# A change to a kernel

A Trainium2 kernel in raw Bass. Each change is traced through the code before it is run; then its result is given, and at the end why.

## The inputs

From the reference program:

~~~python
kernel_name = 'mk_adj_resnorm_d1_adj_r2_9b4b28'
_drawn_inputs = setup_inputs
def setup_inputs(seed: int=0):
    np.random.seed(seed)
    _w = jnp.asarray
    def _rec_inputs():
        import jax
        import jax.numpy as jnp
        _gk = jax.random.key(seed)
        x = -0.0005207 + 1.001 * jax.random.normal(jax.random.fold_in(_gk, 1), (4096, 128), jnp.float32)
        _a = jax.random.bernoulli(jax.random.fold_in(_gk, 2), 0.000976562, (4096, 4096))
        _a = jnp.logical_or(_a, jnp.eye(4096, dtype=bool))
        _af = _a.astype(jnp.float32)
        _af = _af * jax.random.uniform(jax.random.fold_in(_gk, 3), (4096, 4096), jnp.float32, 0.05, 1)
        adj = _af
        return (x, adj)
    x, adj = _rec_inputs()
    def _L0_gnn_setup():
        import jax, jax.numpy as jnp
        import numpy as np
        N, IN_DIM, HID = (4096, 128, 128)
        def _gcn_layer(x, adj, W, b):
            d_inv_sqrt = (jnp.sum(adj, axis=1) + 1e-09) ** (-0.5)
            msg = d_inv_sqrt[:, None] * adj * d_inv_sqrt[None, :] @ x
            return jax.nn.relu(msg @ W + b)
        key = jax.random.key(seed)
        ks = jax.random.split(key, 9)
        feature_x = jax.random.normal(ks[0], (N, IN_DIM), dtype=jnp.float32)
        spatial_x = jax.random.normal(ks[1], (N, IN_DIM), dtype=jnp.float32)
        adj = jax.random.uniform(ks[2], (N, N), dtype=jnp.float32)
        s_in = 1.0 / np.sqrt(IN_DIM)
        s_hid = 1.0 / np.sqrt(2 * HID)
        W_f = jax.random.uniform(ks[3], (IN_DIM, HID), dtype=jnp.float32, minval=-s_in, maxval=s_in)
        b_f = jax.random.uniform(ks[4], (HID,), dtype=jnp.float32, minval=-s_in, maxval=s_in)
        W_s = jax.random.uniform(ks[5], (IN_DIM, HID), dtype=jnp.float32, minval=-s_in, maxval=s_in)
        b_s = jax.random.uniform(ks[6], (HID,), dtype=jnp.float32, minval=-s_in, maxval=s_in)
        W_att = jax.random.uniform(ks[7], (2 * HID, 1), dtype=jnp.float32, minval=-s_hid, maxval=s_hid)
        b_att = jax.random.uniform(ks[8], (1,), dtype=jnp.float32, minval=-s_hid, maxval=s_hid)
        return {'feature_x': feature_x, 'spatial_x': spatial_x, 'adj': adj, 'W_f': W_f, 'b_f': b_f, 'W_s': W_s, 'b_s': b_s, 'W_att': W_att, 'b_att': b_att}
    _L0_gnn_all = _L0_gnn_setup()
    _L0_gnn_in = {k: v for k, v in _L0_gnn_all.items() if k in ('spatial_x', 'W_f', 'b_f', 'W_s', 'b_s', 'W_att', 'b_att')}
    del _L0_gnn_all
    return {'x': x, 'adj': adj, 'L0_gnn_spatial_x': _L0_gnn_in['spatial_x'], 'L0_gnn_W_f': _L0_gnn_in['W_f'], 'L0_gnn_b_f': _L0_gnn_in['b_f'], 'L0_gnn_W_s': _L0_gnn_in['W_s'], 'L0_gnn_b_s': _L0_gnn_in['b_s'], 'L0_gnn_W_att': _L0_gnn_in['W_att'], 'L0_gnn_b_att': _L0_gnn_in['b_att']}
def setup_inputs(seed=0):
    import zlib
    import numpy as np
    out = dict(_drawn_inputs(seed))
    spreads = {}
    factors = {'L0_gnn_b_f': 3.271, 'L0_gnn_b_s': 2.998, 'L0_gnn_W_att': 5.685}
    for name, (base, spread) in spreads.items():
        noise = np.random.default_rng([zlib.crc32(name.encode()), seed]).standard_normal(out[name].shape)
        drawn = base * np.exp(spread * noise) if base else spread * noise
        out[name] = jnp.asarray(drawn.astype(out[name].dtype))
    for name, factor in factors.items():
        out[name] = (out[name] * factor).astype(out[name].dtype)
    return out
~~~

## The kernel

This version passes the check below.

~~~python
from contextlib import ExitStack
import concourse.bass as bass
from concourse import mybir
ALU = mybir.AluOpType
ACT = mybir.ActivationFunctionType
AX = mybir.AxisListType
F32 = mybir.dt.float32
F32R = mybir.dt.float32r
P = 128
IB = 512
GT = 4
RAWS = 3
SPLITS = 3
NATS = 3
YRING = 8
ROWS = 12
def plan(T):
    G = T // GT
    runs, items = [], []
    def spread(gs, tiles):
        new = [len(runs) + i for i in range(len(gs))]
        runs.extend((g, tiles, i) for i, g in enumerate(gs))
        items.extend([(e, t) for e in new] for t in tiles)
    def column(gs, tiles):
        new = [len(runs) + i for i in range(len(gs))]
        runs.extend((g, tiles, i % 4) for i, g in enumerate(gs))
        blocks = [(e, t) for e in new for t in tiles]
        items.extend(blocks[i:i + 4] for i in range(0, len(blocks), 4))
    low_gs, high_gs = list(range(4)), list(range(4, G))
    for tiles in ([0, 1], [2, 3]):
        spread(low_gs, tiles)
        column(high_gs, tiles)
    for s in range(1, G - 2):
        tiles = list(range(s * GT, (s + 1) * GT))
        if s <= 2:
            spread(low_gs, tiles)
            column(high_gs, tiles)
        else:
            column(low_gs + high_gs, tiles)
    first = len(runs)
    s6, s7 = list(range((G - 2) * GT, (G - 1) * GT)), list(range((G - 1) * GT, T))
    runs.extend((g, s6 + s7, g % 3) for g in range(G))
    order = [(0, s6), (1, s6), (0, s7), (1, s7)] + [(g, s) for g in range(2, G) for s in (s6, s7)]
    items.extend([(first + g, t) for t in s] for g, s in order)
    return runs, items
def build(nc, At, adj, xs_in, W_f, W_s, b_f, b_s, W_att, b_att, out):
    N = adj.shape[0]
    F = W_f.shape[0]
    H = W_f.shape[1]
    H2 = 2 * H
    T = N // P
    G = T // GT
    assert F == P and H == P and T % GT == 0 and G == 8
    runs, items = plan(T)
    K = len(items)
    FINAL = K - 2 * G
    FIRST_LAST = len(runs) - G
    BLK = GT * IB
    assert K == T * G // GT
    def sweeps(k):
        order, i = [], 0
        while i < GT:
            n = i
            while n < GT and items[k][n][0] == items[k][i][0]:
                n += 1
            order += [(j, half) for half in range(2) for j in range(i, n)]
            i = n
        return order
    done_no, last_signal, end_item = {}, {}, {}
    for k in range(K):
        for j, half in sweeps(k):
            e, t = items[k][j]
            if t == runs[e][1][-1]:
                done_no[e, half] = len(done_no) + 1
                last_signal[k] = ("half", len(done_no))
                end_item[e] = k
        j, half = sweeps(k)[-1]
        e, t = items[k][j]
        if t != runs[e][1][-1]:
            last_signal[k] = ("early", 1 + sum(s == "early" for s, n in last_signal.values()))
    evac_order = sorted(range(len(runs)), key=lambda e: done_no[e, 0])
    evac_no = {e: i for i, e in enumerate(evac_order)}
    ends = [end_item[FIRST_LAST + g] for g in range(G)]
    def same_pair_before(e):
        return max((evac_no[d] for d in range(e) if runs[d][2] == runs[e][2]), default=None)
    def same_group_before(e):
        return max((evac_no[d] for d in range(e) if runs[d][0] == runs[e][0]), default=None)
    STEADY = 12
    halves = {k: [] for k in range(K)}
    for k, r in [(0, 0), (1, 1), (4, 2), (5, 3), (8, 4), (9, 5), (10, 6), (11, 7)]:
        halves[k] = [(r, 0), (r, 1)]
    n, k = 16, STEADY
    while n < 2 * T:
        for _ in range(2 if (k - STEADY) % 3 == 0 else 1):
            if n < 2 * T:
                halves[k].append((n // 2, n % 2))
                n += 1
        k += 1
    def y_position(r):
        whole = next(k for k in range(K) if (r, 1) in halves[k])
        s = r // GT
        if s < 2:
            return whole
        free = (s - 1) * G + 2 + (r % GT if s < G - 1 else 0)
        return max(whole, free)
    y_at = {k: [] for k in range(K)}
    for r in range(T):
        y_at[y_position(r)].append(r)
    H_F, H_S, H_ALL = slice(0, H), slice(H, H2), slice(0, H2)
    DIF = slice(H2, H2 + F)
    L_MIX, L_JOIN, L_NORM = 3, 4, 6
    TAIL = G - 1
    PAIRS = [range(u, u + 2) for u in range((G - 1) * GT, T, 2)]
    def group_at(k, lag):
        return next((g for g in range(G) if FINAL + (ends[g] - FINAL) + lag == k), None)
    At_v = At.rearrange("(k p c) -> k p c", p=P, c=BLK)
    adj_v = adj.rearrange("(r p) (h c) -> r h p c", p=P, h=2)
    adj_q = adj.rearrange("(r p) (q c) -> r q p c", p=P, q=4)
    xs_v = xs_in.rearrange("(m p t f) -> m p t f", p=P, t=GT, f=H2)
    out_v = out.rearrange("(r p) f -> r p f", p=P)
    bf_v = b_f.rearrange("(a h) -> a h", a=1).to_broadcast([P, H])
    bs_v = b_s.rearrange("(a h) -> a h", a=1).to_broadcast([P, H])
    watt_v = W_att.rearrange("h a -> a h").to_broadcast([P, H2])
    batt_v = b_att.rearrange("(a h) -> a h", a=1).to_broadcast([P, 1])
    with ExitStack() as ctx:
        def sb(name, shape, dt=F32):
            return ctx.enter_context(nc.sbuf_tensor(name, shape, dt))
        def ps(name, shape, dt=F32):
            return ctx.enter_context(nc.psum_tensor(name, shape, dt))
        def sem(name):
            return ctx.enter_context(nc.semaphore(name))
        raw = sb("raw", [P, RAWS, BLK])
        nat = sb("nat", [P, NATS, N // 2])
        Ah = sb("Ah", [P, SPLITS, BLK], F32R)
        Al = sb("Al", [P, SPLITS, BLK], F32R)
        acc = sb("acc", [P, G, 2, IB])
        Yh = sb("Yh", [P, YRING, H2], F32R)
        Yl = sb("Yl", [P, YRING, H2], F32R)
        xs = sb("xs", [P, T, H2])
        rs = sb("rs", [P, T, 2])
        rs0 = sb("rs0", [P, 6])
        dg = sb("dg", [P, T])
        D = sb("D", [P, T])
        mhalf = sb("mhalf", [P, GT])
        epsc = sb("epsc", [P, GT])
        Wfs = sb("Wfs", [P, H2])
        bias = sb("bias", [P, H2])
        watt = sb("watt", [P, H2])
        batt = sb("batt", [P, 1])
        fin = sb("fin", [P, ROWS, H2 + F])
        lg = sb("lg", [P, T])
        att = sb("att", [P, T])
        st6 = sb("st6", [P, 6])
        mv = sb("mv", [P, T, 2])
        vare = sb("vare", [P, T])
        rstd = sb("rstd", [P, T])
        shift = sb("shift", [P, T])
        less = sb("less", [P, T])
        zero = sb("zero", [P, GT])
        sums = ps("sums", [P, 4, 2, IB])
        raw_in = [sem(f"raw_in{i}") for i in range(RAWS)]
        raw0_in = [sem(f"raw0_in{i}") for i in range(GT)]
        raw1_in = [sem(f"raw1_in{i}") for i in range(GT)]
        nat_in = [sem(f"nat_in{i}") for i in range(NATS)]
        nat0_in = [sem(f"nat0_in{i}") for i in range(4)]
        x_first = sem("x_first")
        xs_sem = [sem(f"xs_in{i}") for i in range(G)]
        const_in = sem("const_in")
        pool_const = sem("pool_const")
        rs_act = sem("rs_act")
        rs_dve = sem("rs_dve")
        part_ok = sem("part_ok")
        dg_ok = sem("dg_ok")
        D_ok = sem("D_ok")
        Yh_ok = sem("Yh_ok")
        Yl_ok = sem("Yl_ok")
        high_ok = sem("high_ok")
        low_ok = sem("low_ok")
        early_done = sem("early_done")
        half_done = sem("half_done")
        evac_ok = sem("evac_ok")
        w_ok = sem("w_ok")
        z_ok = sem("z_ok")
        relu_ok = sem("relu_ok")
        dif_ok = sem("dif_ok")
        res_ok = sem("res_ok")
        hw_ok = sem("hw_ok")
        logit_ok = sem("logit_ok")
        dlogit_ok = sem("dlogit_ok")
        gate_ok = sem("gate_ok")
        y_ok = sem("y_ok")
        stats_ok = sem("stats_ok")
        aggr_ok = sem("aggr_ok")
        vare_ok = sem("vare_ok")
        rstd_ok = sem("rstd_ok")
        less_ok = sem("less_ok")
        shift_ok = sem("shift_ok")
        norm_ok = sem("norm_ok")
        stored = sem("stored")
        block = ctx.enter_context(nc.Block())
        def item_done(eng, k):
            which, n = last_signal[k]
            eng.wait_ge(half_done if which == "half" else early_done, n)
        def raw_here(eng, k, piece):
            if k == 0:
                eng.wait_ge(raw0_in[piece], 16)
            elif k == 1:
                eng.wait_ge(raw1_in[piece], 16)
            else:
                slot = k % RAWS
                before = 1 if slot < 2 else 0
                eng.wait_ge(raw_in[slot], 16 * (k // RAWS + 1 - before))
        def pieces(k):
            return [(i, i + 1) for i in range(GT)] if k < 2 else [(0, GT)]
        def nat_here(eng, n):
            slot = n % NATS
            before = 1 if slot < 2 else 0
            eng.wait_ge(nat_in[slot], 16 * (n // NATS + 1 - before))
        def rows_summed(eng, n):
            if n < 2:
                eng.wait_ge(rs_act, 1 + n)
                eng.wait_ge(rs_dve, 1 + n)
            else:
                eng.wait_ge(rs_act, n + 1)
        @block.sync
        def _(sp):
            def load_item(k):
                if k >= RAWS:
                    sp.wait_ge(low_ok, GT * (k - RAWS + 1))
                if k < 2:
                    for i in range(GT):
                        sp.dma_start(raw[:, k, i * IB:(i + 1) * IB],
                                     At_v[k, :, i * IB:(i + 1) * IB]).then_inc((raw0_in, raw1_in)[k][i], 16)
                else:
                    sp.dma_start(raw[:, k % RAWS, :], At_v[k]).then_inc(raw_in[k % RAWS], 16)
            def load_half(r, h):
                n = 2 * r + h
                if r == 0:
                    for q in (2 * h, 2 * h + 1):
                        sp.dma_start(nat[:, h, (q % 2) * (N // 4):(q % 2 + 1) * (N // 4)],
                                     adj_q[0, q]).then_inc(nat0_in[q], 16)
                    return
                if n >= NATS:
                    rows_summed(sp, n - NATS)
                sp.dma_start(nat[:, n % NATS, :], adj_v[r, h]).then_inc(nat_in[n % NATS], 16)
            def load_x(m):
                sp.dma_start(xs[:, m * GT:(m + 1) * GT, :], xs_v[m]).then_inc(xs_sem[m], 16)
            for k in range(K):
                for r, h in halves[k]:
                    load_half(r, h)
                if k == 0:
                    sp.dma_start(xs[:, 0:1, :], xs_v[0, :, 0:1, :]).then_inc(x_first, 16)
                if k == 1:
                    sp.dma_start(xs[:, 1:GT, :], xs_v[0, :, 1:GT, :]).then_inc(xs_sem[0], 16)
                load_item(k)
                if k == 6:
                    load_x(1)
                if k % G == G - 1 and k // G + 2 < G:
                    load_x(k // G + 2)
                if k == 3 * G:
                    sp.dma_start(Wfs[:, 0:H], W_f).then_inc(const_in, 16)
                    sp.dma_start(Wfs[:, H:H2], W_s).then_inc(const_in, 16)
                    sp.dma_start(bias[:, 0:H], bf_v).then_inc(const_in, 16)
                    sp.dma_start(bias[:, H:H2], bs_v).then_inc(const_in, 16)
                    sp.dma_start(watt[:, :], watt_v).then_inc(const_in, 16)
                    sp.dma_start(batt[:, :], batt_v).then_inc(const_in, 16)
            for r in range(T):
                sp.wait_ge(norm_ok, r + 1)
                sp.dma_start(out_v[r], xs[:, r, 0:F]).then_inc(stored, 16)
            sp.wait_ge(stored, 16 * T)
        @block.tensor
        def _(pe):
            def block_of(k, j, half):
                e, t = items[k][j]
                g, tiles, pair = runs[e]
                first, last = t == tiles[0], t == tiles[-1]
                to = sums[:, pair, half, :]
                hs = slice(half * H, (half + 1) * H)
                cols = slice(j * IB, (j + 1) * IB)
                high, low = Ah[:, k % SPLITS, cols], Al[:, k % SPLITS, cols]
                pe.matmul(to, Yh[:, t % YRING, hs], high, start=first, stop=False)
                pe.matmul(to, Yl[:, t % YRING, hs], high, start=False, stop=False)
                mm = pe.matmul(to, Yh[:, t % YRING, hs], low, start=False, stop=last)
                if last:
                    mm.then_inc(half_done, 1)
                return mm
            def weigh(g):
                pe.wait_ge(evac_ok, 2 * (evac_no[FIRST_LAST + g] + 1))
                if g >= 1:
                    pe.wait_ge(z_ok, GT * g)
                for q in range(GT):
                    for half in range(2):
                        mm = pe.matmul(sums[:, 3, q // 2, (q % 2) * H2 + half * H:(q % 2) * H2 + (half + 1) * H],
                                       acc[:, g, half, q * P:(q + 1) * P],
                                       Wfs[:, half * H:(half + 1) * H], start=True, stop=True)
                    mm.then_inc(w_ok, 1)
            started = set()
            for k in range(K):
                pe.wait_ge(Yl_ok, max(t for e, t in items[k]) + 1)
                if k == FINAL:
                    pe.wait_ge(const_in, 16 * 6)
                if k >= 2:
                    pe.wait_ge(low_ok, GT * (k + 1))
                for step, (j, half) in enumerate(sweeps(k)):
                    if step == GT and group_at(k, 1) is not None:
                        weigh(group_at(k, 1))
                    if k < 2 and half == 0:
                        pe.wait_ge(low_ok, GT * k + j + 1)
                    e = items[k][j][0]
                    if e not in started:
                        started.add(e)
                        if same_pair_before(e) is not None:
                            pe.wait_ge(evac_ok, 2 * (same_pair_before(e) + 1))
                    mm = block_of(k, j, half)
                if last_signal[k][0] == "early":
                    mm.then_inc(early_done, 1)
            weigh(TAIL)
        @block.vector
        def _(dve):
            def low(k):
                if k >= SPLITS:
                    item_done(dve, k - SPLITS)
                for a, b in pieces(k):
                    raw_here(dve, k, a)
                    dve.wait_ge(high_ok, GT * k + b)
                    dve.tensor_tensor(Al[:, k % SPLITS, a * IB:b * IB], raw[:, k % RAWS, a * IB:b * IB],
                                      Ah[:, k % SPLITS, a * IB:b * IB],
                                      ALU.subtract).then_inc(low_ok, b - a)
                    if k < 2 and a == 0:
                        y_low(k)
            def y_low(r):
                dve.wait_ge(Yh_ok, r + 1)
                dve.wait_ge(D_ok, r + 1)
                if r >= YRING:
                    item_done(dve, 8 * (r // GT - 1) - 1)
                dve.scalar_tensor_tensor(out=Yl[:, r % YRING, :], in0=xs[:, r, :], scalar=D[:, r:r + 1],
                                         in1=Yh[:, r % YRING, :].bitcast(F32), op0=ALU.mult,
                                         op1=ALU.subtract).then_inc(Yl_ok, 1)
            def evacuate(e):
                g, tiles, pair = runs[e]
                for half in range(2):
                    dve.wait_ge(half_done, done_no[e, half])
                    if same_group_before(e) is None:
                        dve.tensor_copy(acc[:, g, half, :], sums[:, pair, half, :]).then_inc(evac_ok, 1)
                    else:
                        dve.wait_ge(evac_ok, 2 * same_group_before(e) + half + 1)
                        dve.tensor_tensor(acc[:, g, half, :], sums[:, pair, half, :], acc[:, g, half, :],
                                          ALU.add).then_inc(evac_ok, 1)
            def affine(r):
                q = r % GT
                dve.wait_ge(w_ok, 2 * (r // 2 + 1))
                if r == 0:
                    dve.wait_ge(const_in, 16 * 6)
                if r >= ROWS:
                    dve.wait_ge(y_ok, r - ROWS + 1)
                dve.scalar_tensor_tensor(out=fin[:, r % ROWS, H_ALL],
                                         in0=sums[:, 3, q // 2, (q % 2) * H2:(q % 2 + 1) * H2],
                                         scalar=D[:, r:r + 1], in1=bias[:, :], op0=ALU.mult,
                                         op1=ALU.add).then_inc(z_ok, 1)
            def tail_logit(r):
                dve.wait_ge(relu_ok, r + 1)
                dve.wait_ge(dif_ok, r + 1)
                dve.wait_ge(res_ok, r + 1)
                dve.scalar_tensor_tensor(out=fin[:, r % ROWS, H_ALL], in0=fin[:, r % ROWS, H_ALL], scalar=0.0,
                                         in1=watt[:, :], op0=ALU.add, op1=ALU.mult,
                                         accum_out=lg[:, r:r + 1]).then_inc(dlogit_ok, 1)
            def join(r):
                dve.wait_ge(gate_ok, r + 1)
                dve.wait_ge(dif_ok, r + 1)
                dve.wait_ge(res_ok, r + 1)
                dve.scalar_tensor_tensor(out=xs[:, r, 0:F], in0=fin[:, r % ROWS, DIF], scalar=att[:, r:r + 1],
                                         in1=xs[:, r, 0:F], op0=ALU.mult, op1=ALU.add).then_inc(y_ok, 1)
                dve.wait_ge(y_ok, r + 1)
                if r >= 1:
                    dve.wait_ge(aggr_ok, r)
                dve.bn_stats(st6[:, :], xs[:, r, 0:F]).then_inc(stats_ok, 1)
                dve.wait_ge(stats_ok, r + 1)
                dve.bn_aggr(mv[:, r, :], st6[:, :]).then_inc(aggr_ok, 1)
            def of_group(g):
                return range(g * GT, (g + 1) * GT)
            for q in (1, 3):
                dve.wait_ge(nat0_in[q], 16)
                dve.tensor_reduce(rs0[:, q:q + 1], nat[:, q // 2, N // 4:N // 2], AX.X,
                                  ALU.add).then_inc(rs_dve, 1)
            for k in range(K + 1):
                ended = [e for e in evac_order if end_item[e] == k - 2]
                if len(ended) == GT:
                    evacuate(ended.pop(0))
                if k < K:
                    low(k)
                    for r in y_at[k]:
                        if r >= 2:
                            y_low(r)
                for e in ended:
                    evacuate(e)
                g = group_at(k, L_JOIN)
                if g is not None:
                    for r in of_group(g):
                        join(r)
                g = group_at(k, L_MIX)
                if g is not None:
                    for r in of_group(g):
                        affine(r)
            evacuate(evac_order[-1])
            join(T - 2 * GT)
            join(T - 2 * GT + 1)
            for r in of_group(TAIL):
                affine(r)
            join(T - 2 * GT + 2)
            join(T - 2 * GT + 3)
            for r in of_group(TAIL):
                tail_logit(r)
            for r in of_group(TAIL):
                join(r)
        @block.scalar
        def _(act):
            def high(k):
                if k >= SPLITS:
                    item_done(act, k - SPLITS)
                for a, b in pieces(k):
                    raw_here(act, k, a)
                    act.activation(Ah[:, k % SPLITS, a * IB:b * IB], raw[:, k % RAWS, a * IB:b * IB],
                                   ACT.Copy).then_inc(high_ok, b - a)
                    if k < 2 and a == 0:
                        y_high(k)
            def row_sum(r, h):
                n = 2 * r + h
                if r == 0:
                    act.wait_ge(nat0_in[2 * h], 16)
                    act.activation(nat[:, h, 0:N // 4], nat[:, h, 0:N // 4], ACT.Copy,
                                   accum_out=rs0[:, 2 * h:2 * h + 1]).then_inc(rs_act, 1)
                    return
                nat_here(act, n)
                act.activation(nat[:, n % NATS, :], nat[:, n % NATS, :], ACT.Copy,
                               accum_out=rs[:, r, h:h + 1]).then_inc(rs_act, 1)
            def y_high(r):
                act.wait_ge(D_ok, r + 1)
                if r == 0:
                    act.wait_ge(x_first, 16)
                else:
                    act.wait_ge(xs_sem[r // GT], 16)
                if r >= YRING:
                    item_done(act, 8 * (r // GT - 1) - 1)
                act.activation(Yh[:, r % YRING, :], xs[:, r, :], ACT.Copy,
                               scale=D[:, r:r + 1]).then_inc(Yh_ok, 1)
            def relu(r):
                act.wait_ge(z_ok, r + 1)
                act.activation(fin[:, r % ROWS, H_ALL], fin[:, r % ROWS, H_ALL], ACT.Relu).then_inc(relu_ok, 1)
            def logits(r):
                act.wait_ge(hw_ok, r + 1)
                act.activation(fin[:, r % ROWS, H_ALL], fin[:, r % ROWS, H_ALL], ACT.Copy,
                               accum_out=lg[:, r:r + 1]).then_inc(logit_ok, 1)
            def gate(rows):
                a, b = rows[0], rows[-1] + 1
                if a < T - GT:
                    act.wait_ge(logit_ok, b)
                else:
                    act.wait_ge(dlogit_ok, b - (T - GT))
                act.activation(att[:, a:b], lg[:, a:b], ACT.Sigmoid, bias=batt[:, :]).then_inc(gate_ok, b - a)
            def normalise(r):
                act.wait_ge(shift_ok, r + 1)
                act.activation(xs[:, r, 0:F], xs[:, r, 0:F], ACT.Identity,
                               bias=shift[:, r:r + 1], scale=rstd[:, r:r + 1]).then_inc(norm_ok, 1)
            def of_group(g):
                return range(g * GT, (g + 1) * GT)
            for k in range(K + 2):
                if k < K:
                    for r, h in halves[k]:
                        row_sum(r, h)
                    high(k)
                    for r in y_at[k]:
                        if r >= 2:
                            y_high(r)
                if k == FINAL:
                    act.wait_ge(const_in, 16 * 6)
                g = group_at(k, L_JOIN)
                if g is not None:
                    for r in of_group(g):
                        logits(r)
                    gate(of_group(g))
                g = group_at(k, L_NORM)
                if g is not None:
                    for r in of_group(g):
                        normalise(r)
                g = group_at(k, L_MIX)
                if g is not None:
                    for r in of_group(g):
                        relu(r)
            for r in of_group(TAIL):
                relu(r)
            for r in of_group(TAIL - 1):
                normalise(r)
            for rows in PAIRS:
                gate(rows)
            for r in of_group(TAIL):
                normalise(r)
        @block.gpsimd
        def _(pool):
            def degree(r):
                rows_summed(pool, 2 * r + 1)
                pool.tensor_scalar(dg[:, r:r + 1], rs[:, r, 0:1], rs[:, r, 1:2], 1e-9,
                                   ALU.add, ALU.add).then_inc(dg_ok, 1)
                pool.wait_ge(dg_ok, r + 1)
                pool.tensor_tensor(D[:, r:r + 1], dg[:, r:r + 1], mhalf[:, 0:1], ALU.pow).then_inc(D_ok, 1)
            def degree_of_first():
                rows_summed(pool, 0)
                pool.tensor_scalar(rs0[:, 4:5], rs0[:, 0:1], rs0[:, 1:2], 1e-9,
                                   ALU.add, ALU.add).then_inc(part_ok, 1)
                rows_summed(pool, 1)
                pool.wait_ge(part_ok, 1)
                pool.tensor_scalar(dg[:, 0:1], rs0[:, 2:3], rs0[:, 3:4], rs0[:, 4:5],
                                   ALU.add, ALU.add).then_inc(dg_ok, 1)
                pool.wait_ge(dg_ok, 1)
                pool.tensor_tensor(D[:, 0:1], dg[:, 0:1], mhalf[:, 0:1], ALU.pow).then_inc(D_ok, 1)
            def mix(r):
                f = fin[:, r % ROWS, :]
                pool.wait_ge(relu_ok, r + 1)
                pool.tensor_tensor(f[:, DIF], f[:, H_F], f[:, H_S], ALU.subtract).then_inc(dif_ok, 1)
                pool.tensor_tensor(xs[:, r, 0:F], xs[:, r, 0:F], f[:, H_S], ALU.add).then_inc(res_ok, 1)
                if r < T - GT:
                    pool.wait_ge(dif_ok, r + 1)
                    pool.wait_ge(res_ok, r + 1)
                    pool.tensor_tensor(f[:, H_ALL], f[:, H_ALL], watt[:, :], ALU.mult).then_inc(hw_ok, 1)
            def deviation(rows):
                a, b = rows[0], rows[-1] + 1
                pool.wait_ge(aggr_ok, b)
                pool.tensor_tensor(vare[:, a:b], mv[:, a:b, 1], epsc[:, 0:b - a], ALU.add).then_inc(vare_ok, b - a)
                pool.tensor_tensor(less[:, a:b], zero[:, 0:b - a], mv[:, a:b, 0], ALU.subtract).then_inc(less_ok, b - a)
                pool.wait_ge(vare_ok, b)
                pool.tensor_tensor(rstd[:, a:b], vare[:, a:b], mhalf[:, 0:b - a], ALU.pow).then_inc(rstd_ok, b - a)
                pool.wait_ge(rstd_ok, b)
                pool.wait_ge(less_ok, b)
                pool.tensor_tensor(shift[:, a:b], less[:, a:b], rstd[:, a:b], ALU.mult).then_inc(shift_ok, b - a)
            pool.memset(mhalf[:, :], -0.5).then_inc(pool_const, 1)
            pool.memset(epsc[:, :], 1e-5).then_inc(pool_const, 1)
            pool.memset(zero[:, :], 0.0).then_inc(pool_const, 1)
            pool.wait_ge(pool_const, 3)
            degree_of_first()
            for r in range(1, T):
                degree(r)
            pool.wait_ge(const_in, 16 * 6)
            for g in range(G):
                if g >= 1 and g < TAIL:
                    deviation(range((g - 1) * GT, g * GT))
                for r in range(g * GT, (g + 1) * GT):
                    mix(r)
            deviation(range((TAIL - 1) * GT, TAIL * GT))
            for rows in PAIRS:
                deviation(rows)
def kernel(**inputs):
    import numpy as np
    import concourse.bacc as bacc
    from concourse.bass_utils import run_bass_kernel_spmd
    nc = bacc.Bacc("TRN2", target_bir_lowering=False, num_devices=1)
    adj = np.ascontiguousarray(inputs["adj"])
    T = adj.shape[0] // P
    runs, items = plan(T)
    At = np.empty((len(items), P, GT, IB), adj.dtype)
    for k, blocks in enumerate(items):
        for j, (e, t) in enumerate(blocks):
            g = runs[e][0]
            At[k, :, j, :] = adj[g * IB:(g + 1) * IB, t * P:(t + 1) * P].T
    both = np.concatenate([inputs["x"], inputs["L0_gnn_spatial_x"]], axis=1)
    both = both.reshape(T // GT, GT, P, -1).transpose(0, 2, 1, 3)
    arrays = {"in_At": At.reshape(-1), "in_adj": adj, "in_xs": np.ascontiguousarray(both).reshape(-1)}
    for name in ["W_f", "W_s", "b_f", "b_s", "W_att", "b_att"]:
        arrays[f"in_{name}"] = np.ascontiguousarray(inputs[f"L0_gnn_{name}"])
    args = [nc.dram_tensor(name, a.shape, F32, kind="ExternalInput").ap() for name, a in arrays.items()]
    args.append(nc.dram_tensor("out", inputs["x"].shape, F32, kind="ExternalOutput").ap())
    build(nc, *args)
    return run_bass_kernel_spmd(nc, [arrays], core_ids=[0]).results[0]["out"]
~~~

## The check

Each version is built for the chip and then run in the instruction-level simulator with its race detector on. The run must end, and the outputs must be finite and agree with the reference within bounds. A version can fail by a data race, a semaphore race, a deadlock, NaN or inf, wrong values, a read of memory that it has not written, or a refusal by the build. The simulator fills memory that was never written with NaN and refuses most reads of bytes that still belong to an earlier tile.

## Change 1, to the kernel above

~~~diff
--- before.py
+++ after.py
@@ -21,9 +21,9 @@
         new = [len(runs) + i for i in range(len(gs))]
         runs.extend((g, tiles, i) for i, g in enumerate(gs))
         items.extend([(e, t) for e in new] for t in tiles)
-    def column(gs, tiles):
+    def column(gs, tiles, pairs=4):
         new = [len(runs) + i for i in range(len(gs))]
-        runs.extend((g, tiles, i % 4) for i, g in enumerate(gs))
+        runs.extend((g, tiles, i % pairs) for i, g in enumerate(gs))
         blocks = [(e, t) for e in new for t in tiles]
         items.extend(blocks[i:i + 4] for i in range(0, len(blocks), 4))
     low_gs, high_gs = list(range(4)), list(range(4, G))
@@ -32,11 +32,11 @@
         column(high_gs, tiles)
     for s in range(1, G - 2):
         tiles = list(range(s * GT, (s + 1) * GT))
-        if s <= 2:
+        if s < G - 3:
             spread(low_gs, tiles)
             column(high_gs, tiles)
         else:
-            column(low_gs + high_gs, tiles)
+            column(high_gs[2:] + low_gs + high_gs[:2], tiles, 3)
     first = len(runs)
     s6, s7 = list(range((G - 2) * GT, (G - 1) * GT)), list(range((G - 1) * GT, T))
     runs.extend((g, s6 + s7, g % 3) for g in range(G))
@@ -85,31 +85,39 @@
         return max((evac_no[d] for d in range(e) if runs[d][2] == runs[e][2]), default=None)
     def same_group_before(e):
         return max((evac_no[d] for d in range(e) if runs[d][0] == runs[e][0]), default=None)
-    STEADY = 12
-    halves = {k: [] for k in range(K)}
+    BY_COLUMN = [G - 2, G - 1]
+    FULL = (G - 2) * GT
+    parts = {k: [] for k in range(K)}
     for k, r in [(0, 0), (1, 1), (4, 2), (5, 3), (8, 4), (9, 5), (10, 6), (11, 7)]:
-        halves[k] = [(r, 0), (r, 1)]
-    n, k = 16, STEADY
-    while n < 2 * T:
-        for _ in range(2 if (k - STEADY) % 3 == 0 else 1):
-            if n < 2 * T:
-                halves[k].append((n // 2, n % 2))
-                n += 1
-        k += 1
+        parts[k] = [2 * r, 2 * r + 1]
+    for n in range(16, 2 * FULL):
+        parts[max(12, n - 5) if n < 36 else 31 + (n - 36) * 8 // 11].append(n)
+    for i in range(2 * GT):
+        parts[FINAL - 5 + i // 2].append(2 * FULL + i)
+    def tile_of(n):
+        return n // 2 if n < 2 * FULL else FULL + n - 2 * FULL
+    def last_part(r):
+        return 2 * r + 1 if r < FULL else 2 * FULL + r - FULL
+    def summed_blocks(k):
+        return [j for j, (e, t) in enumerate(items[k]) if k < FINAL and runs[e][0] in BY_COLUMN]
+    def blocks_summed(k):
+        return sum(len(summed_blocks(i)) for i in range(k + 1))
+    COLLECT = FINAL - 6
     def y_position(r):
-        whole = next(k for k in range(K) if (r, 1) in halves[k])
+        whole = next(k for k in range(K) if last_part(r) in parts[k])
         s = r // GT
         if s < 2:
             return whole
-        free = (s - 1) * G + 2 + (r % GT if s < G - 1 else 0)
-        return max(whole, free)
+        free = (s - 1) * G + 2
+        return max(whole, free) if r < FULL else max(whole, free, COLLECT + 3)
     y_at = {k: [] for k in range(K)}
     for r in range(T):
         y_at[y_position(r)].append(r)
     H_F, H_S, H_ALL = slice(0, H), slice(H, H2), slice(0, H2)
     DIF = slice(H2, H2 + F)
-    L_MIX, L_JOIN, L_NORM = 3, 4, 6
+    L_MIX, L_LOGIT, L_JOIN, L_NORM = 3, 5, 6, 8
     TAIL = G - 1
+    BY_DVE = T - 2 * GT
     PAIRS = [range(u, u + 2) for u in range((G - 1) * GT, T, 2)]
     def group_at(k, lag):
         return next((g for g in range(G) if FINAL + (ends[g] - FINAL) + lag == k), None)
@@ -139,6 +147,8 @@
         xs = sb("xs", [P, T, H2])
         rs = sb("rs", [P, T, 2])
         rs0 = sb("rs0", [P, 6])
+        S = sb("S", [P, len(BY_COLUMN), IB])
+        ones = sb("ones", [P, 1])
         dg = sb("dg", [P, T])
         D = sb("D", [P, T])
         mhalf = sb("mhalf", [P, GT])
@@ -170,6 +180,9 @@
         rs_act = sem("rs_act")
         rs_dve = sem("rs_dve")
         part_ok = sem("part_ok")
+        block_sum_ok = sem("block_sum_ok")
+        collected = sem("collected")
+        column_ok = sem("column_ok")
         dg_ok = sem("dg_ok")
         D_ok = sem("D_ok")
         Yh_ok = sem("Yh_ok")
@@ -216,38 +229,41 @@
             slot = n % NATS
             before = 1 if slot < 2 else 0
             eng.wait_ge(nat_in[slot], 16 * (n // NATS + 1 - before))
-        def rows_summed(eng, n):
+        def part_summed(eng, n):
+            eng.wait_ge(rs_act, n + 1)
             if n < 2:
-                eng.wait_ge(rs_act, 1 + n)
                 eng.wait_ge(rs_dve, 1 + n)
-            else:
-                eng.wait_ge(rs_act, n + 1)
         @block.sync
         def _(sp):
             def load_item(k):
                 if k >= RAWS:
                     sp.wait_ge(low_ok, GT * (k - RAWS + 1))
+                    if summed_blocks(k - RAWS):
+                        sp.wait_ge(block_sum_ok, blocks_summed(k - RAWS))
                 if k < 2:
                     for i in range(GT):
                         sp.dma_start(raw[:, k, i * IB:(i + 1) * IB],
                                      At_v[k, :, i * IB:(i + 1) * IB]).then_inc((raw0_in, raw1_in)[k][i], 16)
                 else:
                     sp.dma_start(raw[:, k % RAWS, :], At_v[k]).then_inc(raw_in[k % RAWS], 16)
-            def load_half(r, h):
-                n = 2 * r + h
+            def load_part(n):
+                r = tile_of(n)
                 if r == 0:
-                    for q in (2 * h, 2 * h + 1):
-                        sp.dma_start(nat[:, h, (q % 2) * (N // 4):(q % 2 + 1) * (N // 4)],
+                    for q in (2 * n, 2 * n + 1):
+                        sp.dma_start(nat[:, n, (q % 2) * (N // 4):(q % 2 + 1) * (N // 4)],
                                      adj_q[0, q]).then_inc(nat0_in[q], 16)
                     return
                 if n >= NATS:
-                    rows_summed(sp, n - NATS)
-                sp.dma_start(nat[:, n % NATS, :], adj_v[r, h]).then_inc(nat_in[n % NATS], 16)
+                    part_summed(sp, n - NATS)
+                if r < FULL:
+                    sp.dma_start(nat[:, n % NATS, :], adj_v[r, n % 2]).then_inc(nat_in[n % NATS], 16)
+                else:
+                    sp.dma_start(nat[:, n % NATS, 0:N // 4], adj_q[r, 3]).then_inc(nat_in[n % NATS], 16)
             def load_x(m):
                 sp.dma_start(xs[:, m * GT:(m + 1) * GT, :], xs_v[m]).then_inc(xs_sem[m], 16)
             for k in range(K):
-                for r, h in halves[k]:
-                    load_half(r, h)
+                for n in parts[k]:
+                    load_part(n)
                 if k == 0:
                     sp.dma_start(xs[:, 0:1, :], xs_v[0, :, 0:1, :]).then_inc(x_first, 16)
                 if k == 1:
@@ -294,6 +310,15 @@
                                        acc[:, g, half, q * P:(q + 1) * P],
                                        Wfs[:, half * H:(half + 1) * H], start=True, stop=True)
                     mm.then_inc(w_ok, 1)
+            def collect():
+                pe.wait_ge(block_sum_ok, blocks_summed(FINAL))
+                pe.wait_ge(evac_ok, 2 * (max(evac_no[e] for e in range(FIRST_LAST) if runs[e][2] == 3) + 1))
+                for i in range(len(BY_COLUMN)):
+                    for q in range(GT):
+                        c = i * GT + q
+                        mm = pe.matmul(sums[:, 3, 0, c:c + 1], S[:, i, q * P:(q + 1) * P], ones[:, :],
+                                       start=True, stop=True)
+                mm.then_inc(collected, 1)
             started = set()
             for k in range(K):
                 pe.wait_ge(Yl_ok, max(t for e, t in items[k]) + 1)
@@ -314,6 +339,8 @@
                     mm = block_of(k, j, half)
                 if last_signal[k][0] == "early":
                     mm.then_inc(early_done, 1)
+                if k == COLLECT:
+                    collect()
             weigh(TAIL)
         @block.vector
         def _(dve):
@@ -357,7 +384,7 @@
                                          in0=sums[:, 3, q // 2, (q % 2) * H2:(q % 2 + 1) * H2],
                                          scalar=D[:, r:r + 1], in1=bias[:, :], op0=ALU.mult,
                                          op1=ALU.add).then_inc(z_ok, 1)
-            def tail_logit(r):
+            def own_logit(r):
                 dve.wait_ge(relu_ok, r + 1)
                 dve.wait_ge(dif_ok, r + 1)
                 dve.wait_ge(res_ok, r + 1)
@@ -382,34 +409,38 @@
                 dve.wait_ge(nat0_in[q], 16)
                 dve.tensor_reduce(rs0[:, q:q + 1], nat[:, q // 2, N // 4:N // 2], AX.X,
                                   ALU.add).then_inc(rs_dve, 1)
-            for k in range(K + 1):
+            for k in range(K):
                 ended = [e for e in evac_order if end_item[e] == k - 2]
-                if len(ended) == GT:
+                while ended and (k < G or len(ended) == GT):
                     evacuate(ended.pop(0))
-                if k < K:
-                    low(k)
-                    for r in y_at[k]:
-                        if r >= 2:
-                            y_low(r)
-                for e in ended:
-                    evacuate(e)
+                low(k)
+                for r in y_at[k]:
+                    if r >= 2:
+                        y_low(r)
                 g = group_at(k, L_JOIN)
                 if g is not None:
                     for r in of_group(g):
                         join(r)
+                for e in ended:
+                    evacuate(e)
                 g = group_at(k, L_MIX)
                 if g is not None:
                     for r in of_group(g):
                         affine(r)
+            for r in of_group(TAIL - 2):
+                join(r)
+            for r in of_group(TAIL - 1):
+                affine(r)
+            for r in of_group(TAIL - 1):
+                own_logit(r)
+            for r in of_group(TAIL - 1)[:-1]:
+                join(r)
             evacuate(evac_order[-1])
-            join(T - 2 * GT)
-            join(T - 2 * GT + 1)
+            join(BY_DVE + GT - 1)
             for r in of_group(TAIL):
                 affine(r)
-            join(T - 2 * GT + 2)
-            join(T - 2 * GT + 3)
             for r in of_group(TAIL):
-                tail_logit(r)
+                own_logit(r)
             for r in of_group(TAIL):
                 join(r)
         @block.scalar
@@ -423,16 +454,20 @@
                                    ACT.Copy).then_inc(high_ok, b - a)
                     if k < 2 and a == 0:
                         y_high(k)
-            def row_sum(r, h):
-                n = 2 * r + h
+            def row_sum(n):
+                r = tile_of(n)
                 if r == 0:
-                    act.wait_ge(nat0_in[2 * h], 16)
-                    act.activation(nat[:, h, 0:N // 4], nat[:, h, 0:N // 4], ACT.Copy,
-                                   accum_out=rs0[:, 2 * h:2 * h + 1]).then_inc(rs_act, 1)
+                    act.wait_ge(nat0_in[2 * n], 16)
+                    act.activation(nat[:, n, 0:N // 4], nat[:, n, 0:N // 4], ACT.Copy,
+                                   accum_out=rs0[:, 2 * n:2 * n + 1]).then_inc(rs_act, 1)
                     return
                 nat_here(act, n)
-                act.activation(nat[:, n % NATS, :], nat[:, n % NATS, :], ACT.Copy,
+                width, h = (N // 2, n % 2) if r < FULL else (N // 4, 0)
+                act.activation(nat[:, n % NATS, 0:width], nat[:, n % NATS, 0:width], ACT.Copy,
                                accum_out=rs[:, r, h:h + 1]).then_inc(rs_act, 1)
+            def column_sums():
+                act.wait_ge(collected, 1)
+                act.activation(rs[:, FULL:T, 1], sums[:, 3, 0, 0:T - FULL], ACT.Copy).then_inc(column_ok, 1)
             def y_high(r):
                 act.wait_ge(D_ok, r + 1)
                 if r == 0:
@@ -452,10 +487,10 @@
                                accum_out=lg[:, r:r + 1]).then_inc(logit_ok, 1)
             def gate(rows):
                 a, b = rows[0], rows[-1] + 1
-                if a < T - GT:
+                if a < BY_DVE:
                     act.wait_ge(logit_ok, b)
                 else:
-                    act.wait_ge(dlogit_ok, b - (T - GT))
+                    act.wait_ge(dlogit_ok, b - BY_DVE)
                 act.activation(att[:, a:b], lg[:, a:b], ACT.Sigmoid, bias=batt[:, :]).then_inc(gate_ok, b - a)
             def normalise(r):
                 act.wait_ge(shift_ok, r + 1)
@@ -463,17 +498,18 @@
                                bias=shift[:, r:r + 1], scale=rstd[:, r:r + 1]).then_inc(norm_ok, 1)
             def of_group(g):
                 return range(g * GT, (g + 1) * GT)
-            for k in range(K + 2):
-                if k < K:
-                    for r, h in halves[k]:
-                        row_sum(r, h)
-                    high(k)
-                    for r in y_at[k]:
-                        if r >= 2:
-                            y_high(r)
+            for k in range(K):
+                for n in parts[k]:
+                    row_sum(n)
+                high(k)
+                if k == COLLECT + 3:
+                    column_sums()
+                for r in y_at[k]:
+                    if r >= 2:
+                        y_high(r)
                 if k == FINAL:
                     act.wait_ge(const_in, 16 * 6)
-                g = group_at(k, L_JOIN)
+                g = group_at(k, L_LOGIT)
                 if g is not None:
                     for r in of_group(g):
                         logits(r)
@@ -486,6 +522,16 @@
                 if g is not None:
                     for r in of_group(g):
                         relu(r)
+            for r in of_group(TAIL - 2):
+                logits(r)
+            gate(of_group(TAIL - 2))
+            for r in of_group(TAIL - 1):
+                relu(r)
+            for r in of_group(TAIL - 3):
+                normalise(r)
+            gate(of_group(TAIL - 1))
+            for r in of_group(TAIL - 2):
+                normalise(r)
             for r in of_group(TAIL):
                 relu(r)
             for r in of_group(TAIL - 1):
@@ -497,27 +543,37 @@
         @block.gpsimd
         def _(pool):
             def degree(r):
-                rows_summed(pool, 2 * r + 1)
+                part_summed(pool, last_part(r))
+                if r >= FULL:
+                    pool.wait_ge(column_ok, 1)
                 pool.tensor_scalar(dg[:, r:r + 1], rs[:, r, 0:1], rs[:, r, 1:2], 1e-9,
                                    ALU.add, ALU.add).then_inc(dg_ok, 1)
                 pool.wait_ge(dg_ok, r + 1)
                 pool.tensor_tensor(D[:, r:r + 1], dg[:, r:r + 1], mhalf[:, 0:1], ALU.pow).then_inc(D_ok, 1)
             def degree_of_first():
-                rows_summed(pool, 0)
+                part_summed(pool, 0)
                 pool.tensor_scalar(rs0[:, 4:5], rs0[:, 0:1], rs0[:, 1:2], 1e-9,
                                    ALU.add, ALU.add).then_inc(part_ok, 1)
-                rows_summed(pool, 1)
+                part_summed(pool, 1)
                 pool.wait_ge(part_ok, 1)
                 pool.tensor_scalar(dg[:, 0:1], rs0[:, 2:3], rs0[:, 3:4], rs0[:, 4:5],
                                    ALU.add, ALU.add).then_inc(dg_ok, 1)
                 pool.wait_ge(dg_ok, 1)
                 pool.tensor_tensor(D[:, 0:1], dg[:, 0:1], mhalf[:, 0:1], ALU.pow).then_inc(D_ok, 1)
+            def sum_block(k, j):
+                g = runs[items[k][j][0]][0] - BY_COLUMN[0]
+                n = blocks_summed(k - 1) + summed_blocks(k).index(j)
+                raw_here(pool, k, j)
+                if n >= 1:
+                    pool.wait_ge(block_sum_ok, n)
+                pool.tensor_tensor(S[:, g, :], S[:, g, :], raw[:, k % RAWS, j * IB:(j + 1) * IB],
+                                   ALU.add).then_inc(block_sum_ok, 1)
             def mix(r):
                 f = fin[:, r % ROWS, :]
                 pool.wait_ge(relu_ok, r + 1)
                 pool.tensor_tensor(f[:, DIF], f[:, H_F], f[:, H_S], ALU.subtract).then_inc(dif_ok, 1)
                 pool.tensor_tensor(xs[:, r, 0:F], xs[:, r, 0:F], f[:, H_S], ALU.add).then_inc(res_ok, 1)
-                if r < T - GT:
+                if r < BY_DVE:
                     pool.wait_ge(dif_ok, r + 1)
                     pool.wait_ge(res_ok, r + 1)
                     pool.tensor_tensor(f[:, H_ALL], f[:, H_ALL], watt[:, :], ALU.mult).then_inc(hw_ok, 1)
@@ -534,17 +590,26 @@
             pool.memset(mhalf[:, :], -0.5).then_inc(pool_const, 1)
             pool.memset(epsc[:, :], 1e-5).then_inc(pool_const, 1)
             pool.memset(zero[:, :], 0.0).then_inc(pool_const, 1)
-            pool.wait_ge(pool_const, 3)
+            pool.memset(S[:, :, :], 0.0).then_inc(pool_const, 1)
+            pool.memset(ones[:, :], 1.0).then_inc(pool_const, 1)
+            pool.wait_ge(pool_const, 5)
             degree_of_first()
-            for r in range(1, T):
-                degree(r)
+            for k in range(FINAL + 1):
+                for r in range(1, T):
+                    if last_part(r) in parts[k]:
+                        degree(r)
+                for j in summed_blocks(k):
+                    sum_block(k, j)
             pool.wait_ge(const_in, 16 * 6)
             for g in range(G):
-                if g >= 1 and g < TAIL:
+                if g == TAIL:
                     deviation(range((g - 1) * GT, g * GT))
                 for r in range(g * GT, (g + 1) * GT):
                     mix(r)
-            deviation(range((TAIL - 1) * GT, TAIL * GT))
+                if 1 <= g < TAIL - 1:
+                    deviation(range((g - 1) * GT, g * GT))
+                if g == TAIL - 2:
+                    deviation(range(g * GT, (g + 1) * GT))
             for rows in PAIRS:
                 deviation(rows)
 def kernel(**inputs):
~~~

### Trace

1. The hunks in order:
 - `plan`: `column` takes `pairs`. Stages s=1..4 now spread and column; s=5 is a column in group order 6,7,0..5 on PSUM pairs 0..2.
 - Schedule: `halves` becomes `parts`; adds `COLLECT`=42, new `y_position`, lags `L_LOGIT`=5, `L_JOIN`=6, `L_NORM`=8, `BY_DVE`=24.
 - Tensors `S` (4096 B), `ones`; semaphores `block_sum_ok`, `collected`, `column_ok`.
 - SP: `load_item` also waits `block_sum_ok`; `load_part` loads only a quarter row for r>=24.
 - PE: `collect` into `sums[:, 3, 0, 0:8]`.
 - DVE: loop to K, evacuation and join moved, new tail.
 - ACT: `row_sum(n)`, `column_sums`, new tail.
 - Pool: two more memsets, `sum_block`, degrees interleaved, deviations reordered.

2. Plan. Items 0-7 cover tiles 0-3. Items 8-15, 16-23, 24-31 and 32-39 cover s=1..4, four spread then four column. Items 40-47 are s=5, one group each, and 48-63 are final, so K=64 and FINAL=48. Ends are 50,51,53,55,57,59,61,63.

3. Is the new row sum the right quantity? `At[k, :, j, :]` is `adj[g rows, t columns].T`, so adding blocks puts column partials on partitions, and `S^T @ ones` gives row sums. Groups 6,7 are rows 3072..4095, tiles 24..31, and c = i*4+q matches `rs[:, FULL:T, 1]`. Blocks before FINAL cover columns 0..3071; `adj_q[r, 3]` covers 3072..4095. Blocks lie in items 3,7 (4 each) and 14,15,22,23,30,31,38,39,40,41: 8+40=48. No element is missed or doubled.

4. Is `S` written before it is read? `pool.memset(S...)` and `ones` are followed by `pool.wait_ge(pool_const, 5)`. Each later `sum_block` waits `block_sum_ok` n, so the read-modify-write chain is ordered. That wait matters: each `sum_block` reads and writes bytes of `S` that an earlier Pool instruction wrote.

5. Can `raw` be overwritten under Pool? The load of item 6 waits `low_ok` 16 and `block_sum_ok` 4 (item 3); the load of 17 waits for item 14's sums; the load of 44 waits for 41's. Pool's `raw_here` value is exact because the next load into that slot is held.

6. Parts. n=16,17 go to k=12; n=35 to 30; n=36 to 31; n=47 to 39; n=48..55 to 43..46. Parts stay in order, and `rs_act` grows by one per part. Slot 0 at n=48 waits 16*16: loads n=3,6..48 number 16. The r=0 path keeps its `nat0_in` and `rs_dve` waits. `load_part(n)` waits for part n-3.

7. Does Y arrive on time? Tile 11: y at 18, used at item 19. Tile 15: 26, used at 27. Tile 19: 33, used at 35. Tile 23: 39, used at 40. Tiles 24..27: 45, used at 48. Tiles 28..31: 50, used at 50 after `low(50)`. Ring reuse: r=24 waits `item_done(39)`, the last use of tiles 16..19; r=28 waits 47, the last use of tiles 20..23. The xs groups 5,6,7 are loaded at k=31,39,47, before y at 34,45,50.

8. Can Pool's blocked degrees starve `collect`? `degree(24)` sits at Pool k=43 and waits `column_ok`. All 48 block sums are at k<=41, earlier in Pool's stream. PE collects after item 42, and ACT does `column_sums` at k=45 after `high(45)`, which needs only item 42. No cycle forms.

9. PSUM pair 3. The last prior run there is s=4 group 7, ending at 39 and evacuated at DVE k=41; `collect` waits for both its halves through `evac_ok`. Items 40-63 use pairs 0..2, so the bank is free. Each one-column output has `start=True`, clearing bits but not data (the skill's PSUM page), so earlier columns survive. ACT reads after `collected`, which rides the last matmul.

10. Does `weigh(0)` at item 51 overwrite the bank while ACT reads? It has no direct `column_ok` wait. However, item 48 needs `Yl_ok` 28, which needs `D_ok` 28, and Pool issued that after `pool.wait_ge(column_ok, 1)`. The order is transitive through semaphores.

11. Evacuation order. For k<8 all ended runs are evacuated before `low(k)`: k=3 waits item 1, k=5 item 3, nothing later. At k=37 one of four goes first, freeing pair 0 for item 36. Item 32 pair 3 waits for the run ending 31, evacuated at DVE k=33 after `low(33)` and `y_low(19)`; those need PE only through item 30. For s=5, item 40 needs the evacuation of the run ending 36, and item 43 that of the run ending 40. Items 48,49 need DVE 48,49, which need only items 45,46.

12. Final lags. `affine` and `relu` run at 53,54,56,58,60,62 for groups 0..5. Logits run at 55,56,58,60,62 for 0..4, joins at 56,57,59,61,63 for 0..4, norms at 58,59,61,63 for 0..3. The tails supply relu 6,7; logits 5; joins 5,6,7; norms 4..7. Each row occurs once, in counter order.

13. Does a join ahead of an evacuation deadlock? DVE 59: `join(2)` needs `gate(2)` at ACT 58, which needs mix 2, which follows deviation 0, needing `join(0)` at DVE 56. None needs `weigh(4)` in PE item 58, which waits for DVE 59. At DVE 63, `join(4)` needs `gate(4)` at ACT 62 and mix 4. ACT 62's relu 5 needs `weigh(5)` in item 60, whose evacuation is at DVE 61. `normalise(3)` at ACT 63 needs deviation 3, after mix 4 and join 3.

14. Tail. Pool runs mix 5, deviations 4 and 5, mix 6, deviation 6, mix 7. Deviation 5 needs `join(5)`, which DVE issues before `affine(6)`; ACT does `gate(5)` before `relu(6)`. `own_logit(6)` then gets mix 6, `gate(6)` waits `dlogit_ok` 4, join 6 follows, then group 7. The wait `b - BY_DVE` gives 4, 6, 8. `fin` slots: `affine(24)` waits `y_ok` 13, from join 3 at k=61.

15. Space in bytes: raw and nat 49152, Ah/Al 49152, acc 32768, Y 16384, xs 32768, S 4096, weights 3072, fin 18432: 205824, plus about 1650 small, about 207500 of about 212800. PSUM stays at 16 KiB. Semaphores remain under the 256 on the core, of which some are reserved. Pool touches no PSUM, ACT's read is fp32, and `collect` uses fp32 operands as `weigh` does.

16. The riskiest new access is `collect` and its read in pair 3's first bank, closed by the `evac_ok` wait, `collected`, and the D/Y chain of step 10. No ordering hole or cycle was found; the forecast is a pass, with residual doubt over the long cross-engine schedule.

Verdict before the run: it passes the check (chance of passing: 86 in 100).

### Result

The version passed the check. It also gave the right result on a Trainium2 chip.

## Why change 1 passed

A near version deadlocked:

~~~text
DeadlockException: Deadlock detected!
simulate(): machine quiescent with 7 timeline(s) still parked — deadlock:
  Core 0: ACT waits for PL, PL waits for ACT.
  Core 0: ACT is stuck at I-3712 (EventSemaphore, just before kernel.py:479): D_ok (Sem136) is 24 and must be >= 25. PL I-4267 (TensorTensor, kernel.py:552) would add 1, but comes 1 instruction after I-4265, where PL is stuck; 7 more instructions would add to it.
  Core 0: PL is stuck at I-4265 (TensorScalarPtr, kernel.py:549): column_ok (Sem134) is 0 and must be >= 1. ACT I-3741 (Activation, kernel.py:470) would add 1, but comes 16 instructions after I-3712, where ACT is stuck.
[cut]
~~~

From that version to this one:

~~~diff
--- before.py
+++ after.py
@@ -110,5 +110,5 @@
             return whole
         free = (s - 1) * G + 2
-        return max(whole, free)
+        return max(whole, free) if r < FULL else max(whole, free, COLLECT + 3)
     y_at = {k: [] for k in range(K)}
     for r in range(T):
~~~

The break that the near version shows, and that this version avoids, is a loop between ACT and Pool over tiles 24 to 31. Their degrees wait on `pool.wait_ge(column_ok, 1)`, raised by ACT's own `column_sums()`. ACT issues that at `k == COLLECT + 3`, which is 45. Any `y_high(r)` with r >= 24 placed earlier in ACT's stream waits on `D_ok` for a degree that ACT has not yet enabled.

`last_part` of tiles 24 and 25 sits at k=43, and `free` for tile 24 is (6-1)*8+2 = 42. Without the clamp, their `y_high` lands at k=43, two trips before `column_sums`. The near version's message shows this: ACT stuck with `D_ok` 24 needing 25 (`y_high(24)` waits r + 1 = 25), Pool stuck on `column_ok` 0 needing 1, the adder being 16 instructions later on ACT.

This version's `max(whole, free, COLLECT + 3)` gives 45 for tiles 24 to 27 and leaves 28 to 31 at `free` = 50. Within trip 45, `column_sums()` stands before the `y_at` loop. It needs only `collected`, which PE raises after item 42 from 48 block sums at Pool k <= 41, ahead of `degree(24)`.

The rule comes from the code and the message: an engine's stream stops at an unmet wait, so ACT must issue the producer first.

The trace in hindsight. Steps 7 and 8 decided it: tiles 24 to 27 at 45, and `collect` free of Pool's blocked degrees. The trace never compared `y_high(24)` with `column_sums` inside trip 45, nor named the `COLLECT + 3` clamp, so the real risk closed only by its numbers.

One sentence of step 11 is false: "Items 48,49 need DVE 48,49, which need only items 45,46". Item 49 (group 1, pair 1) waits for the run ending at item 47, evacuated at DVE 49, which waits on item 47's `half_done`; still earlier than 49, so no cycle. Step 11's list for k<8 is also incomplete: DVE k=4 waits on item 2 and k=7 on item 5, each again two items back, so its conclusion stands.

The pass settles for the simulator the doubt of step 16 over the cross-engine schedule; the chip's right result is a separate run.

To carry over. When a change makes one engine produce a value that gates another engine's semaphore, check that every wait of the first engine on that semaphore, for a count that needs the value, is issued after the producing instruction, by computing both trip numbers and their order within a shared trip.
